# Two transformer layers with self-attention, cross-attention and mixtures of experts

A Trainium2 kernel in raw Bass, and a series of changes to it. Each change is traced through the code, then its result is given.

The kernel carries 512 tokens of width 256 through layer norms, attention stages, a dense-style expert mixture, cross-attention over 1601 context positions, and a routed expert mixture. Each engine runs its own program, and counted semaphores such as those in `mq` order every hand-over between PE, ACT, DVE, Pool and the DMAs. In the cross-attention, queries and keys are split into bf16 parts laid out as six groups of 16 columns; PE turns them through PSUM, and copies place them in `QT` and `kT`. PE then computes scores once for row maxima and once more with the negated maximum added as two extra rows, ACT takes `Exp`, and PE multiplies by the values. The eight PSUM banks are shared by all phases, so each reuse of a bank has to wait for the reads of its earlier contents.

## The inputs

The reference program's inputs, by name, type and shape:

~~~text
x: float32 [8, 64, 256]
ctx_1024: float32 [8, 1601, 256]
L0_xattn_Wq: float32 [256, 256]
L0_xattn_bq: float32 [256]
L0_xattn_Wk: float32 [256, 256]
L0_xattn_bk: float32 [256]
L0_xattn_Wv: float32 [256, 256]
L0_xattn_bv: float32 [256]
L0_xattn_Wo: float32 [256, 256]
L0_xattn_bo: float32 [256]
L0_attn_Wq: float32 [256, 256]
L0_attn_bq: float32 [256]
L0_attn_Wl: float32 [256, 64]
L0_attn_bl: float32 [64]
L0_attn_Wk: float32 [64, 256]
L0_attn_bk: float32 [256]
L0_attn_Wv: float32 [64, 256]
L0_attn_bv: float32 [256]
L0_attn_Wo: float32 [256, 256]
L0_attn_bo: float32 [256]
L0_ffn_gate_w: bfloat16 [32, 256]
L0_ffn_bias: float32 [32]
L0_ffn_W1: bfloat16 [32, 256, 128]
L0_ffn_W3: bfloat16 [32, 256, 128]
L0_ffn_W2: bfloat16 [32, 128, 256]
L0_ffn_sw1: bfloat16 [128, 256]
L0_ffn_sw3: bfloat16 [128, 256]
L0_ffn_sw2: bfloat16 [256, 128]
L1_xattn_Wq: float32 [256, 256]
L1_xattn_Wkv: float32 [256, 32]
L1_xattn_Wo: float32 [256, 256]
L1_attn_Wqkv: float32 [768, 256]
L1_attn_bqkv: float32 [768]
L1_attn_Wout: float32 [256, 256]
L1_attn_bout: float32 [256]
L1_attn_gamma: float32 [256]
L1_attn_beta: float32 [256]
L1_ffn_Wg: float32 [256, 8]
L1_ffn_bg: float32 [8]
L1_ffn_W1: float32 [8, 256, 1024]
L1_ffn_b1: float32 [8, 1024]
L1_ffn_W2: float32 [8, 1024, 256]
L1_ffn_b2: float32 [8, 256]
~~~

## The kernel

This version passes the check below. Parts that the changes do not touch are left out, as marked.

~~~python
import concourse.bass as bass
from concourse import mybir
from contextlib import ExitStack
F32 = mybir.dt.float32
BF16 = mybir.dt.bfloat16
F16 = mybir.dt.float16
U32 = mybir.dt.uint32
I32 = mybir.dt.int32
ALU = mybir.AluOpType
ACT = mybir.ActivationFunctionType
AX = mybir.AxisListType
P = 128
NB, T, D = 8, 64, 256
TOK = NB * T
TT = TOK // P
C = D // P
H, HD = 16, 16
SCALE = HD ** -0.5
NEG = -3.0e38
EPS = 1e-5
S = 1601
KT_N = -(-S // P)
SP = KT_N * P
K_LAST = S - (KT_N - 1) * P
NPART = 6
KQ = NPART * HD
KQ2 = KQ + 2
NH, HS = 2 * NB, 7
REM0 = 3 * 512
REM = S - REM0
REM_AT = REM + REM % 2
CH = 13
E0, E0T, I0, K0, CAP = 32, 33, 128, 4, 256
E1, DH = 8, 1024
XS = 64.0
MORE = TOK // P - 1
NBLK = E1 + MORE
HC = DH // P
WSLOTS = 4
W_COLS = {"0x": 0, "0a": 4 * D, "1x": 6 * D + 64, "1a": 8 * D + 96, "g": 12 * D + 96}
W_TOTAL = 12 * D + 96 + E1
BC = {n: 2 * i for i, n in enumerate(["0x_q", "0x_k", "0x_v", "0a_q", "0a_k", "0a_v", "1a_q", "1a_k", "1a_v"])}
BC_L = 18
BR = {n: D * i for i, n in enumerate(["0x_o", "0a_o", "1a_o", "gamma", "beta"])}
BR_E, BR_G, BR_TOTAL = 5 * D, 5 * D + E0, 5 * D + E0 + E1
CF = {"ident": 0, "vmask": 128, "iota": 132, "blk": 260, "power": 276}
CF_TOTAL = 280
CB = {"ident": 0, "mask": 128, "upper": 640, "ones": 768}
CB_TOTAL = 896
def build(nc, a, out, scratch_x, scratch_y, scratch_g):
    with ExitStack() as ctx:
        def sb(name, shape, dt=F32):
            return ctx.enter_context(nc.sbuf_tensor(name, shape, dt))
        def sem(name):
            return ctx.enter_context(nc.semaphore(name))
# ... lines 56 to 59 left out
        wkv_l = sb("latent_kv_weights", [64, 2 * D])
        bcol = sb("bias_columns", [P, 20])
        brow = sb("bias_rows", [P, BR_TOTAL])
        gate_w = sb("gate_weights", [P, C, E0], BF16)
        x = sb("x", [P, TT, D])
        xn = sb("xn", [P, TT, D])
        xb = sb("x_plus_bias", [P, TT, D])
        xnT = sb("xnT", [P, C, TOK])
        srcT = sb("ctx64T", [P, C, TOK])
        yT = sb("yT", [P, C, TOK])
        stats = sb("ln_stats", [P, TT, 6])
        mv = sb("ln_mean_var", [P, TT, 2])
        rstd = sb("ln_rstd", [P, TT, 1])
        zero_f = sb("zeros", [P, D])
        gelu_warm = sb("gelu_warm", [P, 1])
        exp_warm = sb("exp_warm", [P, 1])
        kT = sb("ctx_kT", [P, NB, SP], BF16)
        v_ctx = sb("ctx_v", [P, NB, KT_N, 32])
        R1 = sb("region1", [P, 11008])
        ctx_ring = [R1[:, i * C * SP:(i + 1) * C * SP].rearrange("p (c s) -> p c s", c=C) for i in range(3)]
        HALF = C * DH
        halves = [R1[:, i * HALF:(i + 1) * HALF] for i in range(5)] + [
            kT[:].rearrange("p b s -> p (b s)").bitcast(F32)[:, i * HALF:(i + 1) * HALF] for i in range(3)]
        w1_s = [halves[2 * i].rearrange("p (c n) -> p c n", c=C) for i in range(WSLOTS)]
        w2_s = [halves[2 * i + 1].rearrange("p (k n) -> p k n", k=HC) for i in range(WSLOTS)]
        v_flat = v_ctx[:].rearrange("p b t n -> p (b t n)")
        b2_s = v_flat[:, 0:NBLK * D].rearrange("p (j n) -> p j n", j=NBLK)
        b1_s = v_flat[:, NBLK * D:NBLK * D + NBLK * HC].rearrange("p (j k) -> p j k", j=NBLK)
        R2 = sb("region2", [P, 15200])
        used = [0]
        def r2(n, dt=F32):
            at = used[0]
            used[0] += n
            assert used[0] <= 15200
            ap = R2[:, at:at + n]
            return ap if dt == F32 else ap.bitcast(dt)
# ... lines 96 to 116 left out
        QT = r2(TT * H * P // 2, BF16).rearrange("p (b h q) -> p b h q", b=NB, h=H)
        NP_ = 4
# ... lines 119 to 121 left out
        NM = [r2(4, BF16).rearrange("p (q c) -> p q c", c=2) for _ in range(2)]
# ... lines 123 to 167 left out
        ps = ctx.enter_context(nc.psum_tensor("ps", [P, 8, 512], F32))
        def bank(i, n=512):
            return ps[:, i, 0:n]
# ... lines 171 to 176 left out
        ones_b = cb[:, CB["ones"]:CB["ones"] + 128]
        def w(key, at, n):
            o = W_COLS[key] + at
            return lambda c, lo=0, k=n: wall[:, c, o + lo:o + lo + k]
        def chunks_by(u):
            return min(CH * NH, CH + 3 * (u + 1), 20 + -(-CH * (u + 1) // HS))
        QUERY_TURNS = {(g, 5): (1 + g // 2, g % 2) for g in range(2 * TT - 2)}
        def key_tiles(s):
            return [k for k in (2 * s, 2 * s + 1) if k < KT_N]
        def sems(prefix, names):
            return {n: sem(f"{prefix}_{n}") for n in names.split()}
        const_in = sem("const_in")
# ... lines 189 to 193 left out
        prep = sem("prep")
        var_ready = sem("var_ready")
        rstd_ready = sem("rstd_ready")
        dve_chain = [sem("dve_chain"), 0]
        pool_chain = [sem("pool_chain"), 0]
        kv = sems("kv", "proj turn_sb turned raw split dup keys_ps keys_lo keys_hi vals")
        ATT = "ln xt_ps xt bk q_ps k_ps v_ps lat_ps lat qe ke ve v0 xb sc z ex pt_ps pt pv y yt_ps yt o_ps x"
        PER_STAGE = {"ln": TT, "xt_ps": 2, "xt": 2, "bk": 1, "q_ps": 2, "k_ps": 2, "v_ps": NB, "lat_ps": 0, "lat": 0,
                     "qe": 2, "ke": 8, "ve": 4, "v0": 1, "xb": 1, "sc": TT, "z": TT, "ex": TT, "pt_ps": TT, "pt": 2 * TT,
                     "pv": TT, "y": TT, "yt_ps": 2, "yt": 2, "o_ps": TT, "x": TT}
        att = sems("attn", ATT)
        st = {n: {**att, "stage": i} for i, n in enumerate(("0x", "0a", "1a"))}
        st["0x"]["front"] = 6
        def base(s, name):
            return s["stage"] * PER_STAGE[name] if "stage" in s else 0
        mq = sems("mq", "ln xt_ps xt q_ps qhi qf qs qdup qt_ps qt qt_b a_ps a_max nm row_ps row s_ps exp pv o o_ps y y_ps yt out_ps x")
        m0 = sems("m0", "ln xt_ps xt x_hi x_lo log_ps sig mask pos_ps gate gt_ps gt up_a up_b silu t g r hi mid lo down x gates_out")
        gb_in = [sem(f"gb_in{i}") for i in range(4)]
        w0_in = [sem(f"w0_in{i}") for i in range(4)]
        m1 = sems("m1", "zero zeroed ln xt_ps xt log_ps mask pos_ps slot sent h_ps act y_ps y back out xg_ps xgt")
        w1_in = [sem(f"w1_in{i}") for i in range(WSLOTS)]
        w2_in = [sem(f"w2_in{i}") for i in range(WSLOTS)]
        bias_in = sem("bias_in")
        more_bias_in = sem("more_bias_in")
        stored = sem("stored")
        XG = [(0, 1), (1, 5), (5, NBLK)]
        xg_in = [sem(f"xg_in{i}") for i in range(len(XG))]
        out_done = sem("out_done")
        def link(eng, chain, ins):
            chain[1] += 1
            ins.then_inc(chain[0], 1)
            eng.wait_ge(chain[0], chain[1])
        def bc(ap, shape):
            return ap.to_broadcast(shape)
        CFG = {"0x": (True, "0x_q", "0x_k", "0x_v", "0x_o", srcT),
# ... lines 229 to 232 left out
        def _(sp):
# ... lines 234 to 246 left out
            sp.wait_ge(kv["proj"], NB)
            sp.wait_ge(m0["ln"], TT)
            for n in range(4):
                sp.dma_start(w0[n], a["moe0"][n]).then_inc(w0_in[n], 16)
# ... lines 251 to 260 left out
            def expert(j):
                return j if j < E1 else sp.value_load(f_bi[0:1, j - E1:j - E1 + 1], min_val=0, max_val=E1 - 1)
            def load_w1(j):
                sp.dma_start(w1_s[j % WSLOTS], w1_v[bass.ds(expert(j), 1)].rearrange("e p c n -> p (e c) n")).then_inc(w1_in[j % WSLOTS], 16)
            def load_w2(j):
                sp.dma_start(w2_s[j % WSLOTS], w2_v[bass.ds(expert(j), 1)].rearrange("e p k n -> p (e k) n")).then_inc(w2_in[j % WSLOTS], 16)
            def store(lo_, hi_):
                sp.wait_ge(m1["y"], hi_)
                sp.dma_start(scratch_y[lo_ * P:hi_ * P, :].rearrange("(j p) n -> p j n", p=P), y_f[:, lo_:hi_, :]).then_inc(stored, 16)
# ... lines 270 to 274 left out
            load_w1(2)
            sp.wait_ge(mq["pv"], NH * HS)
            sp.dma_start(b1_s[:, 0:E1, :], a["b1"]).then_inc(bias_in, 16)
            sp.dma_start(b2_s[:, 0:E1, :].rearrange("p j n -> p (j n)"), a["b2row"].partition_broadcast(P)).then_inc(bias_in, 16)
# ... lines 279 to 286 left out
            for j in range(WSLOTS, NBLK):
                sp.wait_ge(m1["h_ps"], 2 * (j - WSLOTS + 1))
                load_w1(j)
                sp.wait_ge(m1["y_ps"], j - WSLOTS + 1)
                load_w2(j)
                if j == 7:
# ... lines 293 to 300 left out
        def _(pool):
            def lk(ins):
                link(pool, pool_chain, ins)
            for i in range(3):
                pool.memset(ctx_ring[i][:, :, S:SP], 0.0).then_inc(prep, 1)
            for i in range(2):
                pool.memset(Ks[i][:, :, KQ:KQ2], 1.0).then_inc(prep, 1)
            lk(pool.memset(v_ctx[:], 0.0))
            lk(pool.memset(v_ctx[:, :, :, 16:17], 1.0))
# ... lines 310 to 314 left out
            def context_tile(b):
                pool.wait_ge(kv["raw"], b + 1)
                pool.tensor_copy(v_ctx[:, b, :, 0:16], kvs[b % 2][:, :, 16:32]).then_inc(kv["vals"], 1)
                k6 = Ks[b % 2][:, :, 0:KQ].rearrange("p t (g d) -> p t g d", d=HD)
                pool.wait_ge(kv["split"], b + 1)
                pool.tensor_copy(k6[:, :, 2], k6[:, :, 0])
                pool.tensor_copy(k6[:, :, 4], k6[:, :, 0])
                pool.tensor_copy(k6[:, :, 5], k6[:, :, 1]).then_inc(kv["dup"], 3)
            roots = [0]
            def root(lo_=0, hi_=TT):
                roots[0] += 1
                pool.wait_ge(var_ready, roots[0])
                lk(pool.tensor_scalar(rstd[:, lo_:hi_], mv[:, lo_:hi_, 1:2], EPS, None, ALU.add))
                pool.tensor_tensor(rstd[:, lo_:hi_], rstd[:, lo_:hi_], cf[:, CF["power"]:CF["power"] + hi_ - lo_].unsqueeze(2), ALU.pow).then_inc(rstd_ready, 1)
            def attn(n, clear):
# ... lines 330 to 337 left out
                root()
                pool.wait_ge(s["ln"], base(s, "ln") + TT)
                pool.tensor_tensor(xb[:], src_x[:], bc(brow[:, o:o + D].unsqueeze(1), [P, TT, D]),
                                   ALU.add).then_inc(s["xb"], 1)
# ... lines 342 to 347 left out
            for b in range(1, NB):
                context_tile(b)
            attn("0a", False)
            root()
            pool.wait_ge(m0["ln"], TT)
            for n in range(E0T):
                pool.wait_ge(m0["hi"], n + 1)
                if n >= 2:
                    pool.wait_ge(m0["lo"], n - 1)
                pool.tensor_tensor(hr[n % 2], t2[n % 2], hp[n % 4][0], ALU.subtract).then_inc(m0["r"], 1)
            root(0, 1)
            root(1, TT)
            for t in range(TT):
                a_ = slice(t * H, (t + 1) * H)
                Qg = Qs[:, a_, :].rearrange("p a (g d) -> p a g d", d=HD)
                pool.wait_ge(mq["qf" if t else "qhi"], t + 1)
                if t:
                    lk(pool.tensor_tensor(q_r1[:, a_, :], qf[:, a_, :], Qg[:, :, 0], ALU.subtract))
                    pool.tensor_copy(Qg[:, :, 1], Qg[:, :, 0])
                    lk(pool.tensor_copy(Qg[:, :, 2], q_r1[:, a_, :]))
                    pool.tensor_tensor(Qg[:, :, 4], q_r1[:, a_, :], Qg[:, :, 2], ALU.subtract)
                    pool.tensor_copy(Qg[:, :, 3], Qg[:, :, 0])
                else:
                    pool.tensor_copy(Qg[:, :, 3], Qg[:, :, 0])
                    pool.wait_ge(mq["qs"], 1)
                pool.tensor_copy(Qg[:, :, 5], Qg[:, :, 2]).then_inc(mq["qdup"], 1)
            pool.wait_ge(mq["x"], TT)
            attn("1a", True)
            root()
            pool.wait_ge(m1["ln"], TT)
            pool.wait_ge(m1["zeroed"], 16)
            pool.wait_ge(m1["slot"], 2)
            for t in range(TT):
                pool.indirect_dma_start(
                    out=scratch_x[:, :], out_offset=bass.IndirectOffsetOnAxis(ap=f_si[:, t:t + 1], axis=0),
                    in_=xn[:, t, :], in_offset=None).then_inc(m1["sent"], 16)
            pool.wait_ge(stored, 16 * 4)
            for t in range(TT):
                pool.indirect_dma_start(
# ... lines 387 to 390 left out
        def _(act):
# ... lines 392 to 399 left out
            def kv_projected(b):
                act.wait_ge(kv["proj"], b + 1)
                if b >= 2:
                    act.wait_ge(kv["turned"], b - 1)
                act.activation(kvT_sb[b % 2][0:96, :], ps[0:96, b % 2, :], ACT.Copy)
                act.activation(kvT_sb[b % 2][96:128, 0:P], ps[96:128, b % 2, 0:P], ACT.Copy).then_inc(kv["turn_sb"], 2)
            def kv_turned(b):
                act.wait_ge(kv["turned"], b + 1)
                if b >= 2:
                    act.wait_ge(kv["vals"], b - 1)
                    act.wait_ge(kv["split"], b - 1)
                src = ps[:, 2 + b % 2, :].rearrange("p (u g n) -> p g u n", u=4, g=4)
                act.activation(kvs[b % 2][:, 0:12, :].rearrange("p (g u) n -> p g u n", g=3), src[:, 0:3], ACT.Copy)
                act.activation(kvs[b % 2][:, 12, :], src[:, 3, 0], ACT.Copy).then_inc(kv["raw"], 1)
            def keys_turned(b):
                act.wait_ge(kv["keys_ps"], b + 1)
                act.activation(kT[0:KQ2, b, 0:1024], ps[0:KQ2, 4, :].bitcast(BF16), ACT.Copy).then_inc(kv["keys_lo"], 1)
            def turned_x(s):
                act.wait_ge(s["xt_ps"], base(s, "xt_ps") + 1)
                act.activation(xnT[:, 0, :], bank(s.get("front", 0)), ACT.Copy).then_inc(s["xt"], 1)
            def attn_front(n):
                masked, qb, kb, vb, ob, src = CFG[n]
# ... lines 422 to 428 left out
                for m in range(C):
                    act.wait_ge(s["q_ps"], base(s, "q_ps") + m + 1)
                    act.activation(q_T[:, m, :], bank((f or 2) + m), ACT.Identity,
                                   bias=bcol[:, BC[qb] + m:BC[qb] + m + 1]).then_inc(s["qe"], 1)
# ... lines 433 to 440 left out
                if n != "0a":
                    act.wait_ge(s["v0"], 2 if s["stage"] == 0 else 4)
                for xh in range(2):
                    act.activation(v_sm[64 * xh:64 * xh + 64, 0:4, :, 16 * xh:16 * xh + 16],
                                   ps[64 * xh:64 * xh + 64, 6, :].rearrange("p (b j d) -> p b j d", b=4, j=8),
                                   ACT.Copy).then_inc(s["ve"], 1)
                yield
            def attn_back(n):
                masked, qb, kb, vb, ob, src = CFG[n]
                s = st[n]
                for i in range(TT + 1):
                    if i < TT:
                        act.wait_ge(s["z"], base(s, "z") + i + 1)
                        act.activation(z[i % 2], z[i % 2], ACT.Exp, scale=SCALE).then_inc(s["ex"], 1)
                    if i >= 1:
                        t = i - 1
                        act.wait_ge(s["pt_ps"], base(s, "pt_ps") + t + 1)
                        if t >= 2:
                            act.wait_ge(s["pv"], base(s, "pv") + t - 1)
                        act.activation(pT[t % 2][:, 0:4, :], bank(4).rearrange("p (j q) -> p j q", j=4), ACT.Copy).then_inc(s["pt"], 1)
                for c in range(C):
                    act.wait_ge(s["yt_ps"], base(s, "yt_ps") + c + 1)
                    act.activation(yT[:, c, :], bank(c), ACT.Identity,
                                   bias=bcol[:, BC[vb] + c:BC[vb] + c + 1]).then_inc(s["yt"], 1)
            def attn(n):
                for _ in attn_front(n):
                    pass
                attn_back(n)
# ... lines 469 to 482 left out
            turned_x(m0)
            act.wait_ge(m0["xt"], 2)
            act.activation(xp[0], xnT[:], ACT.Copy, scale=XS).then_inc(m0["x_hi"], 1)
            act.wait_ge(m0["log_ps"], 1)
            act.activation(g_sc, bank(4, TT * E0).rearrange("p (t e) -> p t e", e=E0), ACT.Exp, scale=-1.0 / XS).then_inc(m0["sig"], 1)
            def mid(n):
                act.wait_ge(m0["r"], n + 1)
                act.activation(hp[n % 4][1], hr[n % 2], ACT.Copy).then_inc(m0["mid"], 1)
            for n in range(E0T):
                act.wait_ge(m0["up_a"], n + 1)
# ... lines 493 to 495 left out
                if n == 0:
                    act.wait_ge(m0["gt_ps"], 1)
                    act.activation(gT[0:E0, :], ps[0:E0, 5, :], ACT.Copy).then_inc(m0["gt"], 1)
                if n >= 1:
                    mid(n - 1)
                act.wait_ge(m0["g"], n + 1)
                if n >= 4:
                    act.wait_ge(m0["down"], n - 3)
                act.activation(hp[n % 4][0], t2[n % 2], ACT.Copy).then_inc(m0["hi"], 1)
            mid(E0T - 1)
            act.wait_ge(mq["xt_ps"], 1)
            act.activation(xnT[:, :, 0:P], ps[:, 6, 0:256].rearrange("p (c q) -> p c q", c=C), ACT.Copy).then_inc(mq["xt"], 1)
            def scaled_queries(t):
                act.wait_ge(mq["q_ps"], t + 1)
                q_ps = bank((7, 6, 7, 0)[t], D).rearrange("p (h d) -> p h d", h=H)
                if t == 0:
                    act.mul(Qs[:, 0:H, 0:HD], q_ps, SCALE).then_inc(mq["qhi"], 1)
                    act.wait_ge(mq["qhi"], 1)
                    act.activation(Qs[:, 0:H, HD:2 * HD], Qs[:, 0:H, 0:HD], ACT.Copy).then_inc(mq["qf"], 1)
                    return
                act.mul(qf[:, t * H:(t + 1) * H, :], q_ps, SCALE)
                act.mul(Qs[:, t * H:(t + 1) * H, 0:HD], q_ps, SCALE).then_inc(mq["qf"], 1)
            def queries_turned(t, h8, at):
                act.wait_ge(mq["qt_ps"], 2 * t + h8 + 1)
                act.activation(QT[0:KQ, 2 * t:2 * t + 2, 8 * h8:8 * h8 + 8, :].rearrange("p b h q -> p h b q"),
                               ps[0:KQ, at, :].bitcast(BF16).rearrange("p (h b q) -> p h b q", h=8, b=2), ACT.Copy).then_inc(mq["qt"], 1)
            scaled_queries(0)
            for c in range(C):
                act.wait_ge(mq["xt_ps"], 2 + c)
                act.activation(xnT[:, c, P:TOK], bank(c, TOK - P), ACT.Copy).then_inc(mq["xt"], 1)
            act.wait_ge(mq["qt_ps"], 1)
            act.activation(QT[0:KQ, 0:2, 0:4, :].rearrange("p b h q -> p h b q"),
                           ps[0:KQ, 2, 0:256].bitcast(BF16).rearrange("p (h b q) -> p h b q", h=4, b=2), ACT.Copy).then_inc(mq["qt"], 1)
            queries_turned(0, 1, 3)
            for t in range(1, TT):
                scaled_queries(t)
            act.activation(exp_warm[:], xnT[:, 0, 0:1], ACT.Exp)
            def row(g):
                act.wait_ge(mq["row_ps"], g + 1)
                act.activation(QT[KQ:KQ2, g // 2, 8 * (g % 2):8 * (g % 2) + 8, :],
                               ps[KQ:KQ2, 6, :].rearrange("p (h q) -> p h q", h=8), ACT.Copy).then_inc(mq["row"], 1)
            def sums_out(g):
                act.wait_ge(mq["pv"], HS * (g + 1))
                if g >= 2:
                    act.wait_ge(mq["o_ps"], g - 1)
                act.activation(oT[g % 2], bank(7, P), ACT.Copy).then_inc(mq["o"], 1)
            def y_out(b):
                act.wait_ge(mq["y_ps"], b + 1)
                act.activation(yT[:, :, b * T:(b + 1) * T], ps[:, 6, 256:384].rearrange("p (x q) -> p x q", x=2), ACT.Copy).then_inc(mq["yt"], 1)
            row(0)
            for g in range(NH):
                for s_ in range(HS):
                    u = g * HS + s_
                    n_keys = len(key_tiles(s_))
                    act.wait_ge(mq["s_ps"], u + 1)
                    if u >= NP_:
                        act.wait_ge(mq["pv"], u - NP_ + 1)
                    pr = 2 * (u % 2)
                    act.activation(probs[u % NP_][:, 0:512 * n_keys],
                                   ps[:, pr:pr + n_keys, :].rearrange("p b n -> p (b n)"), ACT.Exp).then_inc(mq["exp"], 1)
                    if s_ == 0 and g >= 1:
                        sums_out(g - 1)
# ... lines 558 to 573 left out
            for j in range(NBLK):
                if j == E1:
                    act.wait_ge(more_bias_in, 32 * MORE)
                if j >= 2:
                    act.wait_ge(m1["y_ps"], j - 1)
                for hh in range(2):
                    act.wait_ge(m1["h_ps"], 2 * j + hh + 1)
# ... lines 581 to 585 left out
        def _(dve):
            def lk(ins):
                link(dve, dve_chain, ins)
            dve.wait_ge(prep, 5)
            def split_keys(b):
                kf = kvs[b % 2][:, :, 0:16]
                k6 = Ks[b % 2][:, :, 0:KQ].rearrange("p t (g d) -> p t g d", d=HD)
                dve.wait_ge(kv["raw"], b + 1)
                if b >= 2:
                    dve.wait_ge(kv["keys_ps"], b - 1)
                lk(dve.tensor_copy(k6[:, :, 0], kf))
                lk(dve.tensor_tensor(k_r1, kf, k6[:, :, 0], ALU.subtract))
                lk(dve.tensor_copy(k6[:, :, 1], k_r1))
                dve.tensor_tensor(k6[:, :, 3], k_r1, k6[:, :, 1], ALU.subtract).then_inc(kv["split"], 1)
            def keys_turned(b):
                dve.wait_ge(kv["keys_ps"], b + 1)
                dve.tensor_copy(kT[0:KQ2, b, 1024:SP], ps[0:KQ2, 5, :].bitcast(BF16)[:, 0:SP - 1024]).then_inc(kv["keys_hi"], 1)
            variances = [0]
            def measure(src, lo_=0, hi_=TT):
                for t in range(lo_, hi_):
                    ins = dve.bn_stats(stats[:, t, :], src[:, t, :])
                lk(ins)
                for t in range(lo_, hi_):
                    ins = dve.bn_aggr(mv[:, t, :], stats[:, t, :])
                variances[0] += 1
                ins.then_inc(var_ready, 1)
                return variances[0]
            def scale(src, dst, done, n, lo_=0, hi_=TT):
                dve.wait_ge(rstd_ready, n)
                for t in range(lo_, hi_):
                    ins = dve.tensor_scalar(dst[:, t, :], src[:, t, :], mv[:, t, 0:1], rstd[:, t, :], ALU.subtract, ALU.mult)
                    if done is not None:
                        ins.then_inc(done, 1)
                if done is None:
                    lk(ins)
            def normalise(src, dst, done):
                scale(src, dst, done, measure(src))
            def turned_x(s):
                dve.wait_ge(s["xt_ps"], base(s, "xt_ps") + 2)
                dve.tensor_copy(xnT[:, 1, :], bank(s.get("front", 0) + 1)).then_inc(s["xt"], 1)
# ... lines 626 to 689 left out
            def after_stage(s):
                dve.wait_ge(s["x"], base(s, "x") + TT)
            def attn(n):
                for _ in attn_front(n):
                    pass
                attn_back(n)
# ... lines 696 to 715 left out
            dve.wait_ge(m0["x_hi"], 1)
            dve.scalar_tensor_tensor(out=xp[1], in0=xnT[:], scalar=XS, in1=xp[0], op0=ALU.mult, op1=ALU.subtract).then_inc(m0["x_lo"], 1)
            dve.wait_ge(m0["sig"], 1)
            lk(dve.tensor_scalar(g_sc, g_sc, 1.0, None, ALU.add))
# ... lines 720 to 740 left out
            dve.scalar_tensor_tensor(out=g_w, in0=ps[:, 4, 128:256].rearrange("p (t e) -> p t e", e=E0),
                                     scalar=float(CAP), in1=g_w, op0=ALU.is_lt, op1=ALU.mult).then_inc(m0["gate"], 1)
            def lo(n):
                dve.wait_ge(m0["mid"], n + 1)
                dve.tensor_tensor(hp[n % 4][2], hr[n % 2], hp[n % 4][1], ALU.subtract).then_inc(m0["lo"], 1)
            for n in range(E0T):
                dve.wait_ge(m0["silu"], n + 1)
# ... lines 748 to 757 left out
                else:
                    if n >= 2:
                        dve.wait_ge(m0["r"], n - 1)
                    dve.wait_ge(gb_in[n % 4], 16 * (n // 4 + (n % 4 != 0)))
                    dve.tensor_tensor(t2[n % 2], gb[n % 4], tb, ALU.mult).then_inc(m0["g"], 1)
                if n >= 1:
                    lo(n - 1)
            lo(E0T - 1)
            dve.wait_ge(m0["down"], E0T)
            y0 = ps[:, 6:8, :].rearrange("p b (t n) -> p (b t) n", n=D)
            dve.tensor_tensor(x[:, 0, :], y0[:, 0, :], x[:, 0, :], ALU.add).then_inc(m0["x"], 1)
            dve.wait_ge(m0["x"], 1)
            first = measure(x, 0, 1)
            dve.tensor_tensor(x[:, 1:TT, :], y0[:, 1:TT, :], x[:, 1:TT, :], ALU.add).then_inc(m0["x"], TT - 1)
            after_stage(m0)
            rest = measure(x, 1, TT)
            scale(x, xn, mq["ln"], first, 0, 1)
            scale(x, xn, mq["ln"], rest, 1, TT)
            Qg = Qs[:, 0:H, :].rearrange("p a (g d) -> p a g d", d=HD)
            q_ps = bank(7, D).rearrange("p (h d) -> p h d", h=H)
            dve.wait_ge(mq["qhi"], 1)
            dve.scalar_tensor_tensor(Qg[:, :, 2], q_ps, SCALE, Qg[:, :, 0], ALU.mult, ALU.subtract).then_inc(mq["qs"], 1)
            lk(dve.scalar_tensor_tensor(q_r1[:, 0:H, :], q_ps, SCALE, Qg[:, :, 0], ALU.mult, ALU.subtract))
            dve.wait_ge(mq["qs"], 1)
            dve.tensor_tensor(Qg[:, :, 4], q_r1[:, 0:H, :], Qg[:, :, 2], ALU.subtract).then_inc(mq["qs"], 1)
            dve.wait_ge(mq["qt_ps"], 1)
            dve.tensor_copy(QT[0:KQ, 0:2, 4:8, :].rearrange("p b h q -> p h b q"),
                            ps[0:KQ, 6, 0:256].bitcast(BF16).rearrange("p (h b q) -> p h b q", h=4, b=2)).then_inc(mq["qt_b"], 1)
            def maxima(lo_, hi_):
                for n in range(lo_, hi_):
                    g, j = n // CH, n % CH
                    dve.wait_ge(mq["a_ps"], n + 1)
                    if j < CH - 1:
                        ins = dve.tensor_reduce(mp[g % 2][:, j // 3, j % 3:j % 3 + 1], bank(4 + n % 2), AX.X, ALU.max)
                    else:
                        ins = dve.tensor_reduce(mp[g % 2][:, :, 3], bank(4 + n % 2, 4 * REM_AT).rearrange("p (q k) -> p q k", q=4)[:, :, 0:REM],
                                                AX.X, ALU.max)
                    ins.then_inc(mq["a_max"], 1)
                    if j == CH - 1:
                        dve.wait_ge(mq["a_max"], CH * (g + 1))
                        lk(dve.tensor_reduce(nm, mp[g % 2], AX.X, ALU.max, negate=True))
                        if g >= 2:
                            dve.wait_ge(mq["row_ps"], g - 1)
                        lk(dve.tensor_copy(NM[g % 2][:, :, 0], nm))
                        dve.tensor_tensor(NM[g % 2][:, :, 1], nm, NM[g % 2][:, :, 0], ALU.subtract).then_inc(mq["nm"], 1)
            def outputs(g):
                dve.wait_ge(mq["o_ps"], g + 1)
                o = ps[:, 6, 0:P].rearrange("p (c n) -> p c n", c=4)
                lk(dve.reciprocal(rc[g % 2], o[:, :, 16]))
                b, r = g // 2, g % 2
                if b >= 2:
                    dve.wait_ge(mq["y_ps"], b - 1)
                dve.tensor_tensor(yn[b % 2][:, r], o[:, :, 0:16], bc(rc[g % 2].unsqueeze(2), [P, 4, HD]), ALU.mult).then_inc(mq["y"], 1)
            def add_out(t):
                dve.wait_ge(mq["out_ps"], t + 1)
                dve.tensor_tensor(x[:, t, :], bank(4 + t % 2, D), x[:, t, :], ALU.add).then_inc(mq["x"], 1)
            maxima(0, chunks_by(-1))
# ... lines 815 to 860 left out
            def block_turned(j):
                dve.wait_ge(m1["xg_ps"], j + 1)
                if j >= 2:
                    dve.wait_ge(m1["h_ps"], 2 * (j - 1))
                dve.tensor_copy(xgT[j % 2], bank(0, D).rearrange("p (c n) -> p c n", c=C)).then_inc(m1["xgt"], 1)
# ... lines 866 to 878 left out
        def _(pe):
# ... lines 880 to 882 left out
            def kv_project(b):
                pe.wait_ge(ctx_in[b % 3], 16 * (b // 3 + 1))
                if b >= 2:
                    pe.wait_ge(kv["turn_sb"], 2 * (b - 1))
                for c in range(C):
                    for g in range(4):
                        n = 512 if g < 3 else P
                        ins = pe.matmul(ps[32 * g:32 * g + 32, b % 2, 0:n], wkv_sb[:, c, :], ctx_ring[b % 3][:, c, 512 * g:512 * g + n],
                                        start=(c == 0), stop=(c == C - 1))
                ins.then_inc(kv["proj"], 1)
            def kv_turn(b):
                pe.wait_ge(kv["turn_sb"], 2 * (b + 1))
                if b >= 2:
                    pe.wait_ge(kv["raw"], b - 1)
                for u in range(4):
                    r = P if u == 0 else 96
                    ins = pe.transpose(ps[:, 2 + b % 2, u * P:u * P + r], kvT_sb[b % 2][0:r, u * P:(u + 1) * P], ident[0:r, 0:r])
                ins.then_inc(kv["turned"], 1)
            def keys_turn(b):
                pe.wait_ge(kv["dup"], 3 * (b + 1))
                pe.wait_ge(kv["split"], b + 1)
                if b >= 1:
                    pe.wait_ge(kv["keys_lo"], b)
                    pe.wait_ge(kv["keys_hi"], b)
                for t in range(KT_N):
                    at = ps[0:KQ2, 4 + t // 8, :].bitcast(BF16)[:, (t % 8) * P:(t % 8 + 1) * P]
                    ins = pe.transpose(at, Ks[b % 2][:, t, 0:KQ2], ident_b)
                ins.then_inc(kv["keys_ps"], 1)
            def turn_x(s):
                pe.wait_ge(s["ln"], base(s, "ln") + TT)
                for c in range(C):
                    for t in range(TT):
                        ins = pe.transpose(ps[:, s.get("front", 0) + c, t * P:(t + 1) * P], xn[:, t, c * P:(c + 1) * P], ident)
                    ins.then_inc(s["xt_ps"], 1)
            def mm2(dst, lhs, rhs):
                for c in range(C):
                    ins = pe.matmul(dst, lhs(c), rhs(c), start=(c == 0), stop=(c == C - 1))
                return ins
# ... lines 921 to 1021 left out
            def attn(n):
                for _ in attn_front(n):
                    pass
                attn_back(n)
# ... lines 1026 to 1054 left out
            def up(n):
                wn = w0[n % 4]
                pe.wait_ge(w0_in[n % 4], 16 * (n // 4 + 1))
                if n >= 2:
                    pe.wait_ge(m0["t"], n - 1)
                for half, dst in ((0, n % 2), (1, 2 + n % 2)):
                    for c in range(C):
                        for k in range(2):
                            ins = pe.matmul(bank(dst), wn[:, c * 256 + half * 128:c * 256 + half * 128 + 128], xp[k][:, c, :],
                                            start=(c == 0 and k == 0), stop=(c == 1 and k == 1))
                    ins.then_inc(m0["up_a" if half == 0 else "up_b"], 1)
            up(0)
            up(1)
# ... lines 1068 to 1077 left out
            def down(n):
                pe.wait_ge(m0["lo"], n + 1)
                for t in range(TT):
                    for k in range(3):
                        ins = pe.matmul(ps[:, 6 + t // 2, (t % 2) * D:(t % 2) * D + D], hp[n % 4][k][:, t * P:(t + 1) * P],
                                        w0[n % 4][:, 512:768], start=(n == 0 and k == 0 and t % 2 == 0),
                                        stop=(n == E0T - 1 and k == 2), skip_group_check=True)
                ins.then_inc(m0["down"], 1)
            for n in range(E0T):
                if n >= 2:
                    up(n)
                if n >= 2:
                    down(n - 2)
            down(E0T - 2)
            down(E0T - 1)
            wq, wo = w("1x", 0, D), w("1x", D + 32, D)
            pe.wait_ge(mq["ln"], 1)
            pe.wait_ge(m0["x"], TT)
            for c in range(C):
                ins = pe.transpose(ps[:, 6, c * P:(c + 1) * P], xn[:, 0, c * P:(c + 1) * P], ident)
            ins.then_inc(mq["xt_ps"], 1)
            def queries(t):
                pe.wait_ge(mq["xt"], 3 if t else 1)
                if t == 1:
                    pe.wait_ge(mq["qt_b"], 1)
                mm2(bank((7, 6, 7, 0)[t], D), lambda c: xnT[:, c, t * P:(t + 1) * P], lambda c: wq(c)).then_inc(mq["q_ps"], 1)
            def turn_queries(t, h8, at):
                if t == 0:
                    pe.wait_ge(mq["qs"], 2)
                    pe.wait_ge(mq["qf"], 1)
                else:
                    pe.wait_ge(mq["qt"], 2 * t + h8)
                pe.wait_ge(mq["qdup"], t + 1)
                for i in range(8):
                    to, j = (6, i - 4) if (t, h8) == (0, 0) and i >= 4 else (at, i)
                    ins = pe.transpose(ps[0:KQ, to, :].bitcast(BF16)[:, j * P:(j + 1) * P], Qs[:, t * H + 8 * h8 + i, :], ident_b)
                ins.then_inc(mq["qt_ps"], 1)
            def maxima(lo_, hi_):
                for n in range(lo_, hi_):
                    g, j = n // CH, n % CH
                    b, r = g // 2, g % 2
                    if j == 0:
                        pe.wait_ge(mq["qt"], 2 * (b // 2) + r + 1)
                    if n == 6:
                        pe.wait_ge(mq["qt_b"], 1)
                    if n >= 2:
                        pe.wait_ge(mq["a_max"], n - 1)
                    at = 4 + n % 2
                    if j < CH - 1:
                        h, c = 8 * r + 2 * (j // 3), j % 3
                        ins = pe.matmul(bank(at), QT[0:KQ, b, h:h + 2, :].rearrange("p h q -> p (h q)"),
                                        kT[0:KQ, b, 512 * c:512 * c + 512], start=True, stop=True)
                    else:
                        for q in range(4):
                            h = 8 * r + 2 * q
                            ins = pe.matmul(ps[:, at, q * REM_AT:q * REM_AT + REM], QT[0:KQ, b, h:h + 2, :].rearrange("p h q -> p (h q)"),
                                            kT[0:KQ, b, REM0:S], start=True, stop=True, skip_group_check=True)
                    ins.then_inc(mq["a_ps"], 1)
            def rows(g):
                pe.wait_ge(mq["nm"], g + 1)
                if g >= 1:
                    pe.wait_ge(mq["row"], g)
                if g >= 2:
                    pe.wait_ge(mq["y"], g - 1)
                if g >= 3:
                    pe.wait_ge(mq["yt"], (g - 1) // 2)
                for q in range(4):
                    ins = pe.matmul(ps[KQ:KQ2, 6, q * P:(q + 1) * P], NM[g % 2][:, q, :], ident_b, start=True, stop=True, skip_group_check=True)
                ins.then_inc(mq["row_ps"], 1)
            def scores(u):
                g, s_ = u // HS, u % HS
                b, r = g // 2, g % 2
                if s_ == 0:
                    pe.wait_ge(mq["row"], g + 1)
                if u >= 2:
                    pe.wait_ge(mq["exp"], u - 1)
                for i, k in enumerate(key_tiles(s_)):
                    ins = pe.matmul(bank(2 * (u % 2) + i), kT[0:KQ2, b, k * P:(k + 1) * P],
                                    QT[0:KQ2, b, 8 * r:8 * r + 8, :].rearrange("p h q -> p (h q)"), start=True, stop=True)
                ins.then_inc(mq["s_ps"], 1)
            def values(u):
                g, s_ = u // HS, u % HS
                b = g // 2
                pe.wait_ge(mq["exp"], u + 1)
                if s_ == 0 and g >= 1:
                    pe.wait_ge(mq["o"], g)
                for i, k in enumerate(key_tiles(s_)):
                    rows_ = P if k < KT_N - 1 else K_LAST
                    for c in range(4):
                        ins = pe.matmul(ps[32 * c:32 * c + 32, 7, 0:P], v_ctx[0:rows_, b, k, :],
                                        probs[u % NP_][0:rows_, 512 * i + P * c:512 * i + P * (c + 1)], start=(k == 0), stop=(k == KT_N - 1),
                                        skip_group_check=True)
                ins.then_inc(mq["pv"], 1)
            def turn_out(g):
                pe.wait_ge(mq["o"], g + 1)
                pe.wait_ge(mq["row"], min(g + 2, NH))
                pe.wait_ge(mq["qt"], min(2 * TT, 2 + sum(at <= (g + 1, 1) for at in QUERY_TURNS)))
                pe.transpose(ps[:, 6, 0:P], oT[g % 2], ident).then_inc(mq["o_ps"], 1)
            def turn_y(b):
                pe.wait_ge(mq["y"], 2 * b + 2)
                pe.transpose(ps[:, 6, 256:384], yn[b % 2].rearrange("p r c d -> p (r c d)"), ident).then_inc(mq["y_ps"], 1)
            def project_out(t):
                pe.wait_ge(mq["yt"], 2 * t + 2)
                if t >= 2:
                    pe.wait_ge(mq["x"], t - 1)
                mm2(bank(4 + t % 2, D), lambda c: yT[:, c, t * P:(t + 1) * P], lambda c: wo(c)).then_inc(mq["out_ps"], 1)
            queries(0)
            pe.wait_ge(mq["ln"], TT)
            for c in range(C):
                for t in range(1, TT):
                    ins = pe.transpose(ps[:, c, (t - 1) * P:t * P], xn[:, t, c * P:(c + 1) * P], ident)
                ins.then_inc(mq["xt_ps"], 1)
            turn_queries(0, 0, 2)
            turn_queries(0, 1, 3)
# ... lines 1192 to 1195 left out
            maxima(2 * TT, chunks_by(-1))
            pe.wait_ge(mq["qf"], TT)
            rows(0)
            scores(0)
# ... lines 1200 to 1238 left out
            def turn_block(j):
                for i, (lo_, _) in enumerate(XG):
                    if j == lo_:
                        pe.wait_ge(xg_in[i], 16)
                if j >= 1:
                    pe.wait_ge(m1["xgt"], j)
                for c in range(C):
                    ins = pe.transpose(ps[:, 0, c * P:(c + 1) * P], xg[:, j, c * P:(c + 1) * P], ident)
                ins.then_inc(m1["xg_ps"], 1)
            def up(j):
                pe.wait_ge(m1["xgt"], j + 1)
                pe.wait_ge(w1_in[j % WSLOTS], 16 * (j // WSLOTS + 1))
                for hh in range(2):
                    if j >= 2:
                        pe.wait_ge(m1["act"], 2 * (j - 2) + hh + 1)
                    for k in range(4 * hh, 4 * hh + 4):
                        ins = mm2(ps[:, (1, 6)[j % 2] + hh, (k % 4) * P:(k % 4 + 1) * P],
                                  lambda c: w1_s[j % WSLOTS][:, c, k * P:(k + 1) * P], lambda c: xgT[j % 2][:, c, :])
                    ins.then_inc(m1["h_ps"], 1)
# ... lines 1258 to 1276 left out
def kernel(**inputs):
# ... lines 1278 to 1282 left out
    def cols(b):
        return b.reshape(C, P).T
# ... lines 1285 to 1325 left out
    cb[:, CB["mask"]:CB["mask"] + 512] = _np.tile(_np.where(k[None] > q[:, None], NEG, 0.0), (1, 8))
# ... lines 1327 to 1330 left out
    aps = {k: nc.dram_tensor("in_" + k, v.shape, mybir.dt.from_np(v.dtype), kind="ExternalInput").ap() for k, v in ar.items()}
    out = nc.dram_tensor("out_0", (TOK, D), F32, kind="ExternalOutput").ap()
    sx = nc.dram_tensor("slots_x", (NBLK * P, D), F32, kind="Internal").ap()
    sy = nc.dram_tensor("slots_y", (NBLK * P, D), F32, kind="Internal").ap()
    sg = nc.dram_tensor("gates", (E0, TOK), F32, kind="Internal").ap()
# ... lines 1336 to 1339 left out
~~~

## The check

Each version is built for the chip and then run in the instruction-level simulator with its race detector on. The run must end, and the outputs must be finite and agree with the reference within bounds. A version can fail by a data race (a PSUM bank conflict among them), a semaphore race, a deadlock, NaN or inf, wrong values, a read of memory that it has not written, or a refusal by the build. The simulator fills memory that was never written with NaN and refuses most reads of bytes that still belong to an earlier tile.

## Change 1, to the kernel above

~~~diff
--- before.py
+++ after.py
@@ -782,7 +782,7 @@
             dve.tensor_tensor(Qg[:, :, 4], q_r1[:, 0:H, :], Qg[:, :, 2], ALU.subtract).then_inc(mq["qs"], 1)
             dve.wait_ge(mq["qt_ps"], 1)
             dve.tensor_copy(QT[0:KQ, 0:2, 4:8, :].rearrange("p b h q -> p h b q"),
-                            ps[0:KQ, 6, 0:256].bitcast(BF16).rearrange("p (h b q) -> p h b q", h=4, b=2)).then_inc(mq["qt_b"], 1)
+                            ps[0:KQ, 2, 256:512].bitcast(BF16).rearrange("p (h b q) -> p h b q", h=4, b=2)).then_inc(mq["qt_b"], 1)
             def maxima(lo_, hi_):
                 for n in range(lo_, hi_):
                     g, j = n // CH, n % CH
~~~

The change makes the DVE copy that fills heads 4 to 7 of `QT[0:KQ, 0:2]` read columns 256 to 511 of bank 2 instead of columns 0 to 255 of bank 6. Two things are to be checked: whether `turn_queries(0, 0, 2)` puts heads 4 to 7 in the columns that this copy reads, and whether the ACT and DVE reads of bank 2 are kept apart.

In `turn_queries(0, 0, 2)` the target is `to, j = (6, i - 4) if (t, h8) == (0, 0) and i >= 4 else (at, i)`. Heads 0 to 3 fill bf16 columns 0 to 511 of bank 2, which are fp32 columns 0 to 255. Heads 4 to 7 fill the same columns of bank 6. The DVE copy reads `ps[0:KQ, 2, 256:512]`, where the last writer is `up(32)`: its second half fills all 512 fp32 columns of bank `2 + n % 2` = 2.

Seen as bf16, each old fp32 word yields its low 16 mantissa bits as a separate number. Among 96 × 256 = 24,576 such halves, about one in 256 has an all-ones exponent. DVE therefore reads NaN or inf where it expects queries.

ACT reads `ps[0:KQ, 2, 0:256]` behind `act.wait_ge(mq["qt_ps"], 1)`, and DVE's copy stands behind the same count. Neither waits for the other, so bank 2 also has an unordered pair of reads. That second fault takes both accesses; the stale words spoil DVE's copy alone, so they are met first if that copy issues before ACT's read.

Verdict: it produces NaN or inf.

Result: the version produced NaN or inf.

~~~text
NonfiniteError: ps has 93 nan elements, 0.189208984375%
~~~

## Change 2, to the kernel above

~~~diff
--- before.py
+++ after.py
@@ -72,7 +72,6 @@
         rstd = sb("ln_rstd", [P, TT, 1])
         zero_f = sb("zeros", [P, D])
         gelu_warm = sb("gelu_warm", [P, 1])
-        exp_warm = sb("exp_warm", [P, 1])
         kT = sb("ctx_kT", [P, NB, SP], BF16)
         v_ctx = sb("ctx_v", [P, NB, KT_N, 32])
         R1 = sb("region1", [P, 11008])
@@ -206,7 +205,7 @@
         st["0x"]["front"] = 6
         def base(s, name):
             return s["stage"] * PER_STAGE[name] if "stage" in s else 0
-        mq = sems("mq", "ln xt_ps xt q_ps qhi qf qs qdup qt_ps qt qt_b a_ps a_max nm row_ps row s_ps exp pv o o_ps y y_ps yt out_ps x")
+        mq = sems("mq", "ln xt_ps xt q_ps qf qs qdup qt_ps qt a_ps a_max nm row_ps row s_ps exp pv o o_ps y y_ps yt out_ps x")
         m0 = sems("m0", "ln xt_ps xt x_hi x_lo log_ps sig mask pos_ps gate gt_ps gt up_a up_b silu t g r hi mid lo down x gates_out")
         gb_in = [sem(f"gb_in{i}") for i in range(4)]
         w0_in = [sem(f"w0_in{i}") for i in range(4)]
@@ -360,7 +359,7 @@
             for t in range(TT):
                 a_ = slice(t * H, (t + 1) * H)
                 Qg = Qs[:, a_, :].rearrange("p a (g d) -> p a g d", d=HD)
-                pool.wait_ge(mq["qf" if t else "qhi"], t + 1)
+                pool.wait_ge(mq["qf"], t + 1)
                 if t:
                     lk(pool.tensor_tensor(q_r1[:, a_, :], qf[:, a_, :], Qg[:, :, 0], ALU.subtract))
                     pool.tensor_copy(Qg[:, :, 1], Qg[:, :, 0])
@@ -368,6 +367,7 @@
                     pool.tensor_tensor(Qg[:, :, 4], q_r1[:, a_, :], Qg[:, :, 2], ALU.subtract)
                     pool.tensor_copy(Qg[:, :, 3], Qg[:, :, 0])
                 else:
+                    pool.tensor_copy(Qg[:, :, 1], Qg[:, :, 0])
                     pool.tensor_copy(Qg[:, :, 3], Qg[:, :, 0])
                     pool.wait_ge(mq["qs"], 1)
                 pool.tensor_copy(Qg[:, :, 5], Qg[:, :, 2]).then_inc(mq["qdup"], 1)
@@ -508,11 +508,6 @@
             def scaled_queries(t):
                 act.wait_ge(mq["q_ps"], t + 1)
                 q_ps = bank((7, 6, 7, 0)[t], D).rearrange("p (h d) -> p h d", h=H)
-                if t == 0:
-                    act.mul(Qs[:, 0:H, 0:HD], q_ps, SCALE).then_inc(mq["qhi"], 1)
-                    act.wait_ge(mq["qhi"], 1)
-                    act.activation(Qs[:, 0:H, HD:2 * HD], Qs[:, 0:H, 0:HD], ACT.Copy).then_inc(mq["qf"], 1)
-                    return
                 act.mul(qf[:, t * H:(t + 1) * H, :], q_ps, SCALE)
                 act.mul(Qs[:, t * H:(t + 1) * H, 0:HD], q_ps, SCALE).then_inc(mq["qf"], 1)
             def queries_turned(t, h8, at):
@@ -523,13 +518,10 @@
             for c in range(C):
                 act.wait_ge(mq["xt_ps"], 2 + c)
                 act.activation(xnT[:, c, P:TOK], bank(c, TOK - P), ACT.Copy).then_inc(mq["xt"], 1)
-            act.wait_ge(mq["qt_ps"], 1)
-            act.activation(QT[0:KQ, 0:2, 0:4, :].rearrange("p b h q -> p h b q"),
-                           ps[0:KQ, 2, 0:256].bitcast(BF16).rearrange("p (h b q) -> p h b q", h=4, b=2), ACT.Copy).then_inc(mq["qt"], 1)
+            queries_turned(0, 0, 2)
             queries_turned(0, 1, 3)
             for t in range(1, TT):
                 scaled_queries(t)
-            act.activation(exp_warm[:], xnT[:, 0, 0:1], ACT.Exp)
             def row(g):
                 act.wait_ge(mq["row_ps"], g + 1)
                 act.activation(QT[KQ:KQ2, g // 2, 8 * (g % 2):8 * (g % 2) + 8, :],
@@ -774,15 +766,11 @@
             scale(x, xn, mq["ln"], first, 0, 1)
             scale(x, xn, mq["ln"], rest, 1, TT)
             Qg = Qs[:, 0:H, :].rearrange("p a (g d) -> p a g d", d=HD)
-            q_ps = bank(7, D).rearrange("p (h d) -> p h d", h=H)
-            dve.wait_ge(mq["qhi"], 1)
-            dve.scalar_tensor_tensor(Qg[:, :, 2], q_ps, SCALE, Qg[:, :, 0], ALU.mult, ALU.subtract).then_inc(mq["qs"], 1)
-            lk(dve.scalar_tensor_tensor(q_r1[:, 0:H, :], q_ps, SCALE, Qg[:, :, 0], ALU.mult, ALU.subtract))
+            dve.wait_ge(mq["qf"], 1)
+            lk(dve.tensor_tensor(q_r1[:, 0:H, :], qf[:, 0:H, :], Qg[:, :, 0], ALU.subtract))
+            dve.tensor_copy(Qg[:, :, 2], q_r1[:, 0:H, :]).then_inc(mq["qs"], 1)
             dve.wait_ge(mq["qs"], 1)
             dve.tensor_tensor(Qg[:, :, 4], q_r1[:, 0:H, :], Qg[:, :, 2], ALU.subtract).then_inc(mq["qs"], 1)
-            dve.wait_ge(mq["qt_ps"], 1)
-            dve.tensor_copy(QT[0:KQ, 0:2, 4:8, :].rearrange("p b h q -> p h b q"),
-                            ps[0:KQ, 6, 0:256].bitcast(BF16).rearrange("p (h b q) -> p h b q", h=4, b=2)).then_inc(mq["qt_b"], 1)
             def maxima(lo_, hi_):
                 for n in range(lo_, hi_):
                     g, j = n // CH, n % CH
@@ -1098,8 +1086,8 @@
             ins.then_inc(mq["xt_ps"], 1)
             def queries(t):
                 pe.wait_ge(mq["xt"], 3 if t else 1)
-                if t == 1:
-                    pe.wait_ge(mq["qt_b"], 1)
+                if t == 2:
+                    pe.wait_ge(mq["qf"], 1)
                 mm2(bank((7, 6, 7, 0)[t], D), lambda c: xnT[:, c, t * P:(t + 1) * P], lambda c: wq(c)).then_inc(mq["q_ps"], 1)
             def turn_queries(t, h8, at):
                 if t == 0:
@@ -1109,8 +1097,7 @@
                     pe.wait_ge(mq["qt"], 2 * t + h8)
                 pe.wait_ge(mq["qdup"], t + 1)
                 for i in range(8):
-                    to, j = (6, i - 4) if (t, h8) == (0, 0) and i >= 4 else (at, i)
-                    ins = pe.transpose(ps[0:KQ, to, :].bitcast(BF16)[:, j * P:(j + 1) * P], Qs[:, t * H + 8 * h8 + i, :], ident_b)
+                    ins = pe.transpose(ps[0:KQ, at, :].bitcast(BF16)[:, i * P:(i + 1) * P], Qs[:, t * H + 8 * h8 + i, :], ident_b)
                 ins.then_inc(mq["qt_ps"], 1)
             def maxima(lo_, hi_):
                 for n in range(lo_, hi_):
@@ -1118,8 +1105,6 @@
                     b, r = g // 2, g % 2
                     if j == 0:
                         pe.wait_ge(mq["qt"], 2 * (b // 2) + r + 1)
-                    if n == 6:
-                        pe.wait_ge(mq["qt_b"], 1)
                     if n >= 2:
                         pe.wait_ge(mq["a_max"], n - 1)
                     at = 4 + n % 2
~~~

The change routes query tile 0 through `qf` like the others, has Pool duplicate its high part, turns its first eight heads wholly in bank 2, and drops `qhi`, `qt_b` and `exp_warm`. Two things are to be checked: whether `queries(1)` and `queries(2)` write banks 6 and 7 only after their last readers, and whether `qdup` covers every group of `Qs` that `turn_queries(0, ...)` reads.

`queries(1)` writes bank 6 once `xt` reaches 3. The first of those increments is ACT's copy of `ps[:, 6, 0:256]` into `xnT`. With `to` gone, `turn_queries(0, 0, 2)` fills bf16 columns 0 to 1023 of bank 2 only, so that copy is bank 6's last reader and is counted. Bank 7 is read by the two `act.mul` of `scaled_queries(0)`; DVE now reads `qf` instead. The second `mul`, in ACT's strict FIFO, raises `mq["qf"]`, and `queries(2)` waits for 1. Both writes come after the reads.

A transpose reads 96 columns of `Qs`, six groups. ACT's group 0 is counted by `qf`, DVE's groups 2 and 4 by `qs` reaching 2. Pool writes 1, 3 and 5, and only 5 raises `qdup`. By the Trainium skill (GPSIMD Engine Reference), a core begins its next instruction after finishing its share of the last, and completion needs all eight cores. One `qdup` therefore covers all three groups, and `turn_queries` waits for all three counts.

`queries_turned(0, 0, 2)` moves heads 0 to 7 before raising `qt` to 1, which `maxima` awaits.

Verdict: it passes the check.

Result: the version passed the check.

## Change 3, on top of change 2

~~~diff
--- before.py
+++ after.py
@@ -205,7 +205,7 @@
         st["0x"]["front"] = 6
         def base(s, name):
             return s["stage"] * PER_STAGE[name] if "stage" in s else 0
-        mq = sems("mq", "ln xt_ps xt q_ps qf qs qdup qt_ps qt a_ps a_max nm row_ps row s_ps exp pv o o_ps y y_ps yt out_ps x")
+        mq = sems("mq", "ln xt_ps xt q_ps qhi qf qs qdup qt_ps qt qt_b a_ps a_max nm row_ps row s_ps exp pv o o_ps y y_ps yt out_ps x")
         m0 = sems("m0", "ln xt_ps xt x_hi x_lo log_ps sig mask pos_ps gate gt_ps gt up_a up_b silu t g r hi mid lo down x gates_out")
         gb_in = [sem(f"gb_in{i}") for i in range(4)]
         w0_in = [sem(f"w0_in{i}") for i in range(4)]
@@ -1092,7 +1092,6 @@
             def turn_queries(t, h8, at):
                 if t == 0:
                     pe.wait_ge(mq["qs"], 2)
-                    pe.wait_ge(mq["qf"], 1)
                 else:
                     pe.wait_ge(mq["qt"], 2 * t + h8)
                 pe.wait_ge(mq["qdup"], t + 1)
~~~

The change declares the semaphores `qhi` and `qt_b` again and removes the `qf` wait from the tile 0 branch of `turn_queries`. Two things are to be checked: whether the waits on `qs` and `qdup` order ACT's writes to `Qs` for tile 0 before the transposes that read them, and whether no wait in this version depends on the redeclared `qhi` or `qt_b`.

ACT writes group 0 of `Qs` for tile 0 with the second `act.mul` of `scaled_queries(0)`, and that instruction raises `qf` to 1. DVE waits `dve.wait_ge(mq["qf"], 1)` before forming `q_r1`; from it come group 2, raising `qs` to 1, and group 4, raising it to 2. Pool waits `pool.wait_ge(mq["qf"], t + 1)`, which is 1 for tile 0, before copying groups 1 and 3, then copies group 5 and raises `qdup`. `turn_queries` still waits for `qs` ≥ 2 and `qdup` ≥ 1. Each chain starts behind `qf`, so group 0 is complete before a transpose reads it, and the removed wait added no order.

`qhi` and `qt_b` bring the name list of `mq` from 24 entries to 26. In the version it starts from, the places that once used them wait on other counts: Pool and DVE on `qf`, `queries` on `xt` and, at tile 2, on `qf`, and `maxima` on `qt` and `a_max`. ACT's tile 0 path goes through `queries_turned(0, 0, 2)` on `qt_ps`. The two semaphores rest at 0 with nothing waiting on them.

Verdict: it passes the check.

Result: the version passed the check.
